# A change to a kernel

A Trainium2 kernel in Tile. Each change is traced through the code before it is run; then its result is given, and at the end why.

## The inputs

From the reference program:

~~~python
kernel_name = 'mk_gnn_resnorm_d2_gnn_r8_6564ee'
_drawn_inputs = setup_inputs
def setup_inputs(seed: int=0):
    np.random.seed(seed)
    _w = jnp.asarray
    def _rec_inputs():
        import jax
        import jax.numpy as jnp
        _gk = jax.random.key(seed)
        x = -0.000202 + 1 * jax.random.normal(jax.random.fold_in(_gk, 1), (12500, 256), jnp.float32)
        src = jax.random.randint(jax.random.fold_in(_gk, 2), (200000,), 0, 12500, jnp.int32)
        dst = jax.random.randint(jax.random.fold_in(_gk, 3), (200000,), 0, 12500, jnp.int32)
        _o = jnp.argsort(dst, stable=True)
        src = src[_o]
        dst = dst[_o]
        return (x, src, dst)
    x, src, dst = _rec_inputs()
    def _L0_gnn_setup():
        import jax, jax.numpy as jnp
        import numpy as np
        N_NODES = 3125
        N_EDGES = 50000
        D = 256
        key = jax.random.key(seed)
        k1, k2, k3, k4, k5 = jax.random.split(key, 5)
        feat = jax.random.normal(k1, (N_NODES, D), dtype=jnp.float32)
        src = jax.random.randint(k2, (N_EDGES,), 0, N_NODES, dtype=jnp.int32)
        dst = jax.random.randint(k3, (N_EDGES,), 0, N_NODES, dtype=jnp.int32)
        a = float(np.sqrt(6.0 / (D + D)))
        W1 = jax.random.uniform(k4, (D, D), minval=-a, maxval=a, dtype=jnp.float32)
        W2 = jax.random.uniform(k5, (D, D), minval=-a, maxval=a, dtype=jnp.float32)
        b = jnp.zeros((D,), dtype=jnp.float32)
        return {'feat': feat, 'W1': W1, 'W2': W2, 'b': b, 'src': src, 'dst': dst}
    _L0_gnn_all = _L0_gnn_setup()
    _L0_gnn_in = {k: v for k, v in _L0_gnn_all.items() if k in ('W1', 'W2', 'b')}
    del _L0_gnn_all
    def _L1_gnn_setup():
        import jax, jax.numpy as jnp
        import numpy as np
        N_NODES = 12500
        N_EDGES = 200000
        IN_DIM = 256
        OUT_DIM = 256
        key = jax.random.key(seed)
        k1, k2, k3 = jax.random.split(key, 3)
        x = jax.random.normal(k1, (N_NODES, IN_DIM), dtype=jnp.float32)
        limit = 0.1 * np.sqrt(6.0 / (IN_DIM + OUT_DIM))
        W = jax.random.uniform(k2, (OUT_DIM, IN_DIM), dtype=jnp.float32, minval=-limit, maxval=limit)
        b = jnp.zeros((OUT_DIM,), dtype=jnp.float32)
        edge_index = jax.random.randint(k3, (2, N_EDGES), 0, N_NODES, dtype=jnp.int64)
        return {'x': x, 'W': W, 'b': b, 'edge_index': edge_index}
    _L1_gnn_all = _L1_gnn_setup()
    _L1_gnn_in = {k: v for k, v in _L1_gnn_all.items() if k in ('W', 'b')}
    del _L1_gnn_all
    return {'x': x, 'src': src, 'dst': dst, 'L0_gnn_W1': _L0_gnn_in['W1'], 'L0_gnn_W2': _L0_gnn_in['W2'], 'L0_gnn_b': _L0_gnn_in['b'], 'L1_gnn_W': _L1_gnn_in['W'], 'L1_gnn_b': _L1_gnn_in['b']}
def setup_inputs(seed=0):
    import zlib
    import numpy as np
    out = dict(_drawn_inputs(seed))
    spreads = {'L0_gnn_b': (0.0, 0.8), 'L1_gnn_b': (0.0, 0.1)}
    factors = {'L0_gnn_W2': 3.893}
    for name, (base, spread) in spreads.items():
        noise = np.random.default_rng([zlib.crc32(name.encode()), seed]).standard_normal(out[name].shape)
        drawn = base * np.exp(spread * noise) if base else spread * noise
        out[name] = jnp.asarray(drawn.astype(out[name].dtype))
    for name, factor in factors.items():
        out[name] = (out[name] * factor).astype(out[name].dtype)
    return out
~~~

## The kernel

This version passes the check below. Parts that the changes do not touch are left out, as marked.

~~~python
from contextlib import ExitStack
import numpy as np
import concourse.bass as bass
import concourse.tile as tile
from concourse import mybir
from concourse._compat import with_exitstack
F32 = mybir.dt.float32
F16 = mybir.dt.float16
I32 = mybir.dt.int32
ALU = mybir.AluOpType
AF = mybir.ActivationFunctionType
AX = mybir.AxisListType
PS = bass.MemoryType.PSUM
DR = bass.MemoryType.DRAM
N = 12500
E = 200000
D = 256
P = 128
NT = (N + P - 1) // P
NPAD = NT * P
NCH = (E + P - 1) // P
NQ = (NCH + P - 1) // P
LOSC = 2048.0
BIG = 3.6e9
ECH = 125
EIT = E // ECH
HC = 100
SB = 5
NSA = 22
SMP = 32
DBG = {}
PTAB = (1, 4)
VTAB = ()
SEG = 4
NPIECE = 8
NBUILD = 11
LEAD = 5
DV1 = 0.12
DV2 = 0.45
ZSIG = 5.0
NP1 = 56
NP2 = 48
KS = 68
GB = 4
GU = 2
LAU = 5
WGRP = 0.6
WBUILD = 0.35
WBUILD0 = 0.8
WEXP = 0.3
SH1 = 0.0
SH2 = 0.0
PB = 4
PC = 18
PCAP = PC * P
NG = 25
NS = 32 * NT
def rows_of(t):
    return min(P, N - t * P)
def seg_windows():
    nn = SEG * P
# ... lines 62 to 67 left out
    for k in range(KS):
        e0, e1 = k * P, (k + 1) * P - 1
        lo = int(np.searchsorted(up[1:], e0, side="right"))
        hi = int(np.searchsorted(dn[:nn], e1, side="right")) - 1
        lo = max(0, min(lo, nn - 1))
        hi = max(lo, min(hi, nn - 1))
        win.append((lo // 32, hi // 32))
    return win
WIN = seg_windows()
MW = 32 * max(b - a + 1 for a, b in WIN)
FIRST, LAST = {}, {}
# ... lines 79 to 108 left out
def gnn_kernel(ctx, tc, x, src, dst, W1, W2, b0, W, b1, c_16, c_32, c_sel, c_tri, out):
    nc = tc.nc
    V, A, T_, G_ = nc.vector, nc.scalar, nc.tensor, nc.gpsimd
    cp = ctx.enter_context(tc.tile_pool(name="const", bufs=1))
    dp = ctx.enter_context(tc.tile_pool(name="dram", bufs=1, space=DR))
    tab1 = dp.tile([N, 2 * D], F16, name="tab1")
    tab2 = dp.tile([N, 2 * D], F16, name="tab2")
    x1d = dp.tile([N, D], F32, name="x1d")
    k16 = cp.tile([P, sum(w for _, w in C16)], F16, name="k16")
    nc.sync.dma_start(k16, c_16)
    k32 = cp.tile([P, sum(w for _, w in C32)], F32, name="k32")
# ... lines 120 to 133 left out
    ones = cp.tile([P, 1], F32, name="ones")
    V.memset(ones, 1.0)
    ones16 = cp.tile([P, 1], F16, name="ones16")
    V.memset(ones16, 1.0)
    w1s = cp.tile([P, 2, D], F32, name="w1s")
    w2s = cp.tile([P, 2, D], F32, name="w2s")
    wts = cp.tile([P, 2, D], F32, name="wts")
    b0s = cp.tile([P, D], F32, name="b0s")
    b1s = cp.tile([P, D], F32, name="b1s")
    NSEG = NP1 // SEG
    NPE = NT - NP2
    NPBT = (NPE + PB - 1) // PB
    srcI = cp.tile([P, NSEG * KS], I32, name="srcI")
    drelP = cp.tile([P, NSEG * KS, 2], F16, name="drelP")
    dslP = cp.tile([P, NPE, NG, 2], F16, name="dslP")
    ovS = cp.tile([P, NPBT], I32, name="ovS")
    ovD = cp.tile([P, NPBT, 2], F16, name="ovD")
    ssl = dp.tile([NPE, NT, 32], F16, name="ssl")
    starts = cp.tile([1, NT + NSEG], I32, name="starts")
    r = cp.tile([P, NT], F32, name="r")
    r2k = cp.tile([P, NT], F32, name="r2k")
    rlo = cp.tile([P, NT], F32, name="rlo")
    mask = cp.tile([P, NT], F32, name="mask")
    deg = cp.tile([P, NT], F32, name="deg")
    V.memset(deg, 0.0)
    rdeg = cp.tile([P, NT], F32, name="rdeg")
    bfac = cp.tile([P, NT], F32, name="bfac")
    eps = cp.tile([P, 1], F32, name="eps")
    V.memset(eps, 1e-5)
    mxs = cp.tile([P, NT], F32, name="mxs")
    V.memset(mxs, 0.0)
    bad = cp.tile([1, 1], I32, name="bad")
    TG = 7
    Tt = [cp.tile([P, min(TG, NT - t0), 2 * D], F16, name=f"T{t0}") for t0 in range(0, NT, TG)]
    V.memset(Tt[-1][64:, (NT - 1) % TG], 0.0)
    def trow(b):
        return Tt[b // TG][:, b % TG]
    def pairs(ap, g, h):
        return ap[:, :, None, :].to_broadcast([P, g, h, 2])
    def iot(ap, g, h):
        return ap.rearrange("p (h t) -> p h t", t=2)[:, None].to_broadcast([P, g, h, 2])
    def halves(ap):
        return ap.rearrange("p c (h t) -> p c h t", t=2)
    def xrow(b):
        return Tt[b // TG][:, b % TG].bitcast(F32)
    def load_x(t0):
        xt = Tt[t0 // TG].bitcast(F32)
        g = min(TG, NT - t0)
        gf = g if t0 + g < NT else g - 1
        nc.scalar.dma_start(xt[:, :gf], x[t0 * P:(t0 + gf) * P].rearrange("(g p) d -> p g d", p=P))
        if gf < g:
            nc.scalar.dma_start(xt[:N - (NT - 1) * P, gf], x[(NT - 1) * P:N])
    xgroups = list(range(0, NT, TG))
    with tc.tile_pool(name="p0", bufs=2) as p0, \
            tc.tile_pool(name="oh", bufs=2) as ohp, \
            tc.tile_pool(name="selp", bufs=1) as selp, \
            tc.tile_pool(name="p0ps", bufs=2, space=PS) as pp, \
            tc.tile_pool(name="dfps", bufs=3, space=PS) as dfp, \
            tc.tile_pool(name="hps", bufs=1, space=PS) as hp:
        sel = selp.tile([P, ECH, HC], F16, name="sel")
        for c0 in range(0, ECH, 25):
            nc.scalar.dma_start(sel[:ECH + 1, c0:c0 + 25].rearrange("p c h -> p (c h)"), c_sel[:, c0 * HC:(c0 + 25) * HC])
        wl = selp.tile([P, 2, D], F32, name="wl")
        dall = selp.tile([P, EIT], I32, name="dall")
        def side_loads():
            nc.scalar.dma_start(w1s, W1.rearrange("(k p) n -> p k n", p=P))
            nc.scalar.dma_start(w2s, W2.rearrange("(k p) n -> p k n", p=P))
            nc.scalar.dma_start(b0s, b0[None, :].to_broadcast([P, D]))
            nc.scalar.dma_start(b1s, b1[None, :].to_broadcast([P, D]))
            nc.scalar.dma_start(wl, W.rearrange("(o p) i -> p o i", p=P))
            nc.scalar.dma_start(dall[:ECH], dst.rearrange("(p c) -> p c", p=ECH))
        def side_work():
            for ib in range(2):
                wps = pp.tile([P, D], F32, name="wps", tag="tp")
# ... lines 208 to 211 left out
            dsm = selp.tile([P, ns], I32, name="dsm")
            V.tensor_single_scalar(dsm[:ECH], dall[:ECH].rearrange("p (a b) -> p a b", b=SMP)[:, :, 0], 7,
                                   op=ALU.logical_shift_right)
            dsf = selp.tile([P, ns, 2], F16, name="dsf")
            V.tensor_copy(dsf[:ECH], dsm[:ECH, :, None].to_broadcast([ECH, ns, 2]))
            cmp = selp.tile([P, ns, NT], F16, name="cmp")
            V.tensor_tensor(out=halves(cmp)[:ECH], in0=pairs(dsf, ns, NT // 2)[:ECH], in1=iot(iota16[:, :NT], ns, NT // 2)[:ECH],
                            op=ALU.is_lt)
            cps = hp.tile([1, NT], F32, name="cps")
            for i in range(ns):
                T_.matmul(cps, ones16[:ECH], cmp[:ECH, i], start=(i == 0), stop=(i == ns - 1))
            sf = selp.tile([1, NT], F32, name="sf")
# ... lines 224 to 228 left out
        hist = hp.tile([P, NT], F32, name="hist")
        hth = hp.tile([P, HC], F32, name="hth")
# ... lines 231 to 233 left out
        for q in range(nq):
            nr = min(ECH, EIT - q * ECH)
            e0 = q * ECH * ECH
            sl = p0.tile([P, ECH], I32, name="sl", bufs=4)
            nc.sync.dma_start(sl[:nr], src[e0:e0 + nr * ECH].rearrange("(c e) -> c e", e=ECH))
            hiI = p0.tile([P, ECH], I32, name="hiI")
            loI = p0.tile([P, ECH], I32, name="loI")
            V.tensor_single_scalar(hiI[:nr], sl[:nr], 7, op=ALU.logical_shift_right)
            V.tensor_single_scalar(loI[:nr], sl[:nr], 127, op=ALU.bitwise_and)
            hi = p0.tile([P, ECH], F16, name="hi")
            lo = p0.tile([P, ECH], F16, name="lo")
# ... lines 245 to 249 left out
            tp = pp.tile([P, 2, P], F16, name="tp", tag="tp")
# ... lines 251 to 253 left out
            lP = p0.tile([P, ECH, 2], F16, name="lP")
            V.tensor_copy(lP[:ECH, :nr], tp[:ECH, 0, :nr, None].to_broadcast([ECH, nr, 2]))
            if nd:
                hP = p0.tile([P, ECH, 2], F16, name="hP")
                V.tensor_copy(hP[:ECH, :nd], tp[:ECH, 1, na * SB:nr, None].to_broadcast([ECH, nd, 2]))
                ohh = ohp.tile([P, ECH - NSA * SB, NT], F16, name="ohh")
# ... lines 260 to 263 left out
            def ahead(sb):
                ohl = ohp.tile([P, SB, P], F16, name="ohl", bufs=5)
# ... lines 266 to 269 left out
                if sb < na:
                    df = dfp.tile([P, SB * HC], F32, name="df")
                    T_.matmul(df[:ECH], hi[:ECH + 1], sel[:ECH + 1, sb * SB:(sb + 1) * SB].rearrange("p c h -> p (c h)"),
                              start=True, stop=True)
                    th = ohp.tile([P, SB, HC], F16, name="th", bufs=4)
# ... lines 275 to 292 left out
        hd = selp.tile([P, NT], F32, name="hd")
        hcp = selp.tile([P, HC], F32, name="hcp")
# ... lines 295 to 302 left out
    def transposes(pool, dstt, srcs, R):
        ps = pool.tile([P, len(srcs) * 2, P], F32, name="zTp", tag="zm")
        for j, s in enumerate(srcs):
            for h in range(2):
                T_.transpose(ps[:, 2 * j + h, :R], s[:R, h * P:(h + 1) * P], ident[:R, :R])
        A.copy(dstt[:, :, :R], ps[:, :, :R])
    def drain(gen):
        try:
            while True:
                next(gen)
        except StopIteration as s_:
            return s_.value
    def ln_stats(np_, z, R):
        st = np_.tile([P, 6], F32, name="st")
        V.bn_stats(st[:R], z[:R])
        mv = np_.tile([P, 2], F32, name="mv")
        V.bn_aggr(mv[:R], st[:R])
        rs = np_.tile([P, 1], F32, name="rs")
        A.activation(rs[:R], mv[:R, 1:2], AF.Sqrt, bias=eps[:R])
        V.reciprocal(rs[:R], rs[:R])
        return mv, rs
    def node1(np_, zps, ops, xt, rS, mk, R):
        z1 = np_.tile([P, D], F32, name="z1")
        V.tensor_tensor(out=z1[:R], in0=xt[:R], in1=rS[:R], op=ALU.add)
        z2 = np_.tile([P, D], F32, name="z2")
        V.tensor_tensor(out=z2[:R], in0=xt[:R], in1=rS[:R], op=ALU.mult)
        yield
        zT = np_.tile([P, 4, P], F32, name="zT", tag="zT")
        transposes(zps, zT, [z1, z2], R)
        yield
        ops_ = ops.tile([P, D], F32, name="mm", tag="zm")
# ... lines 334 to 337 left out
        e = np_.tile([P, D], F32, name="e", tag="e")
# ... lines 339 to 341 left out
        sq = np_.tile([P, D], F16, name="sqe", tag="sqe")
        ss = np_.tile([P, 1], F32, name="ss")
# ... lines 344 to 348 left out
        z = np_.tile([P, D], F32, name="z", tag="z")
# ... lines 350 to 352 left out
    def node2(np_, zps, ops, x1t, S2, rd, bf, R):
        zT = np_.tile([P, 2, P], F32, name="zT2", tag="zT")
        transposes(zps, zT, [S2], R)
        yield
        mm = ops.tile([P, D], F32, name="mm", tag="zm")
# ... lines 358 to 360 left out
        u = np_.tile([P, D], F32, name="u", tag="z1")
        V.scalar_tensor_tensor(u[:R], b1s[:R], bf, x1t[:R], op0=ALU.mult, op1=ALU.add)
        z = np_.tile([P, D], F32, name="zz", tag="z")
# ... lines 364 to 366 left out
        o = np_.tile([P, D], F32, name="o", tag="z2")
        V.tensor_scalar(o[:R], z[:R], mv[:R, 0:1], rs[:R], op0=ALU.subtract, op1=ALU.mult)
        return o
    with tc.tile_pool(name="gath", bufs=8) as gp, tc.tile_pool(name="mp", bufs=10) as mp, \
            tc.tile_pool(name="noda", bufs=1) as npa, tc.tile_pool(name="nodb", bufs=1) as npb, \
            tc.tile_pool(name="one", bufs=1) as o1, \
            tc.tile_pool(name="two", bufs=2) as o2, \
            tc.tile_pool(name="gsb", bufs=3) as gsb, \
            tc.tile_pool(name="sps", bufs=2, space=PS) as sp, \
            tc.tile_pool(name="spe", bufs=1, space=PS) as spe, \
            tc.tile_pool(name="gps", bufs=3, space=PS) as gps, \
            tc.tile_pool(name="zps", bufs=1, space=PS) as zps, \
            tc.tile_pool(name="tps", bufs=1, space=PS) as tps:
        xts = {}
        def nload(lay, np_, t):
            R = rows_of(t)
            xt = np_.tile([P, D], F32, name="xt", tag="xt", bufs=2)
            nc.sync.dma_start(xt[:R], (x if lay == 0 else x1d)[t * P:t * P + R])
            xts[t] = xt
        def fn1(np_, t, S):
            R = rows_of(t)
            c = slice(t, t + 1)
            xt = xts.pop(t)
            sq = np_.tile([P, D], F16, name="sqx", tag="sqe")
            A.activation(sq[:R], xt[:R], AF.Square, accum_out=mxs[:R, t:t + 1])
            V.tensor_scalar(mask[:R, c], deg[:R, c], 0.5, None, op0=ALU.is_gt)
            sl = np_.tile([P, D], F32, name="slo", tag="e")
            A.activation(sl[:R], S[:R, D:], AF.Copy, scale=rlo[:R, c])
            rS = np_.tile([P, D], F32, name="rS", tag="z")
# ... lines 396 to 399 left out
            x1t = np_.tile([P, D], F32, name="x1t", tag="z2")
            V.tensor_scalar(x1t[:R], z[:R], mv[:R, 0:1], rs[:R], op0=ALU.subtract, op1=ALU.mult)
            row = np_.tile([P, 2, D], F16, name="row2")
            A.copy(row[:R, 0], x1t[:R])
            d = np_.tile([P, D], F32, name="dif", tag="z1")
# ... lines 405 to 408 left out
        def fn2(np_, t, S):
            R = rows_of(t)
# ... lines 411 to 415 left out
            sl = np_.tile([P, D], F32, name="slo2", tag="e")
            A.activation(sl[:R], S[:R, D:], AF.Copy, scale=1.0 / LOSC)
            S2 = np_.tile([P, D], F32, name="S2", tag="z")
# ... lines 419 to 423 left out
        def start_reg(i, top):
            if not chain:
                return nc.sync.value_load(starts[0:1, i:i + 1], min_val=0, max_val=top)
            with tc.issue_after(chain[-1].ins):
                return nc.sync.value_load(starts[0:1, i:i + 1], min_val=0, max_val=top)
        gens = {}
        def step(t):
            g = gens.get(t)
            if g is not None and next(g, 0) == 0:
                gens.pop(t)
        def begin(t, g):
            gens[t] = g
            step(t)
        def seg_prep(s):
            rv = start_reg(NT + s, E - KS * P)
            sl = o1.tile([P, P], I32, name="ssl_")
            dl = o1.tile([P, P], I32, name="sdl_")
            nc.sync.dma_start(sl[:KS], src[bass.ds(rv, KS * P)].rearrange("(c e) -> c e", e=P))
            chain.append(nc.sync.dma_start(dl[:KS], dst[bass.ds(rv, KS * P)].rearrange("(c e) -> c e", e=P)))
            sf = o1.tile([P, P], F32, name="ssf")
            A.copy(sf[:KS], sl[:KS])
            df = o1.tile([P, P], F16, name="sdf")
            V.tensor_scalar(df[:KS], dl[:KS], base[:KS], float(s * SEG * P), op0=ALU.subtract, op1=ALU.subtract)
            ps = tps.tile([P, P], F32, name="pt", tag="pt")
            T_.transpose(ps[:, :KS], sf[:KS], ident[:KS, :KS])
            V.tensor_copy(srcI[:, s * KS:(s + 1) * KS], ps[:, :KS])
            pd = tps.tile([P, P], F16, name="pd", tag="pt")
            T_.transpose(pd[:, :KS], df[:KS], ident16[:KS, :KS])
            V.tensor_copy(drelP[:, s * KS:(s + 1) * KS], pd[:, :KS, None].to_broadcast([P, KS, 2]))
        def pool_stream(lay, nseg):
# ... lines 454 to 456 left out
            def masks(s, b):
                k0 = b * GB
                c0 = s * KS + k0
                wb = 32 * max(WIN[k][1] - WIN[k][0] + 1 for k in range(k0, k0 + GB))
                m = mp.tile([P, GB, MW], F16, name="M")
                V.tensor_tensor(out=halves(m[:, :, :wb]), in0=iot(iota16[:, :wb], GB, wb // 2),
                                in1=pairs(drelP[:, c0:c0 + GB], GB, wb // 2), op=ALU.is_equal)
                M[s, b] = m
            def front(s, u):
                c0 = s * KS + u * GU
                rt = gp.tile([P, GU, 2 * D], F16, name="rowt")
                Rw[s, u] = rt
                for i in range(GU):
                    G_.indirect_dma_start(out=rt[:, i], out_offset=None, in_=tab[:, :],
                                          in_offset=bass.IndirectOffsetOnAxis(ap=srcI[:, c0 + i:c0 + i + 1], axis=0),
                                          bounds_check=N - 1, oob_is_err=False)
            def degs(s, i):
                t = s * SEG + i
                dg = tps.tile([P, 1], F32, name="dg", tag="pt")
                for blk in range(4 * i, 4 * i + 4):
                    for k in range(FIRST[blk], LAST[blk] + 1):
                        o = 32 * (blk - WIN[k][0])
                        T_.matmul(dg[32 * (blk % 4):32 * (blk % 4) + 32], M[s, k // GB][:, k % GB, o:o + 32], ones16,
                                  start=(k == FIRST[blk]), stop=(k == LAST[blk]))
                V.tensor_copy(deg[:, t:t + 1], dg)
            def back(s, u):
                for i in range(GU):
                    k = u * GU + i
                    for blk in range(WIN[k][0], WIN[k][1] + 1):
                        t, j = s * SEG + blk // 4, blk % 4
                        if t not in S:
                            S[t] = sp.tile([P, 2 * D], F32, name="S")
                            nload(lay, npb, t)
                        o = 32 * (blk - WIN[k][0])
                        T_.matmul(S[t][32 * j:32 * j + 32], M[s, k // GB][:, k % GB, o:o + 32], Rw[s, u][:, i],
                                  start=(k == FIRST[blk]), stop=(k == LAST[blk]))
            NU = KS // GU
            units = [(s, u) for s in range(nseg) for u in range(NU)]
            tile_last = [max(LAST[4 * i + j] for j in range(4)) // GU for i in range(SEG)]
            for n in range(len(units) + LAU):
                if n < len(units):
                    s, u = units[n]
                    if lay == 0 and u == NU // 2 and s + 1 < nseg:
                        L.append((0, lambda s=s: seg_prep(s + 1)))
                    if u % (GB // GU) == 0:
                        L.append((0, lambda s=s, b=u * GU // GB: masks(s, b)))
                    L.append((1, lambda s=s, u=u: front(s, u)))
                    if lay == 0:
                        for i in range(SEG):
                            if tile_last[i] == u:
                                L.append((0, lambda s=s, i=i: degs(s, i)))
                if n >= LAU:
                    s, u = units[n - LAU]
                    L.append((0, lambda s=s, u=u: back(s, u)))
                    for i in range(SEG):
                        if tile_last[i] == u:
                            L.append((0, lambda t=s * SEG + i: begin(t, fn(npb, t, S.pop(t)))))
                            pend += [s * SEG + i] * NPIECE
                    if pend:
                        L.append((0, lambda t=pend.pop(0): step(t)))
            L.extend((0, lambda t=t: step(t)) for t in pend)
            return L
        def bsize(pb):
            return min(PB, NPE - pb * PB)
        prep = {}
        def pe_load(pb):
            n = bsize(pb)
            sI = o2.tile([P, PB, PC], I32, name="psI")
            dI = o2.tile([P, PB, PC], I32, name="pdI")
            if n < PB:
                V.memset(sI, 0)
                V.memset(dI, 0)
            for i in range(n):
                t = NP2 + pb * PB + i
                rv = start_reg(t, E - PCAP)
                nc.sync.dma_start(sI[:, i], src[bass.ds(rv, PCAP)].rearrange("(p c) -> p c", c=PC))
                chain.append(nc.sync.dma_start(dI[:, i], dst[bass.ds(rv, PCAP)].rearrange("(p c) -> p c", c=PC)))
            prep[pb] = dict(s=sI, d=dI)
        def pe_prep(pb):
            t0 = NP2 + pb * PB
            q = prep[pb]
            n = bsize(pb)
            dl = o1.tile([P, PB, PC], F32, name="pdl")
            V.scalar_tensor_tensor(dl, q["d"], float(t0 * P), off, op0=ALU.subtract, op1=ALU.subtract)
            v = o1.tile([P, PB, PC], F32, name="pv")
            V.tensor_scalar(v, dl, 0.0, None, op0=ALU.is_ge)
            V.scalar_tensor_tensor(v, dl, 128.0, v, op0=ALU.is_lt, op1=ALU.mult)
            if n < PB:
                V.memset(v[:, n:], 0.0)
            hI = o1.tile([P, PB, PC], I32, name="phI")
            V.tensor_single_scalar(hI, q["s"], 7, op=ALU.logical_shift_right)
            bP = o2.tile([P, PB, PC, 2], F16, name="pbP")
            V.scalar_tensor_tensor(bP, v[:, :, :, None].to_broadcast([P, PB, PC, 2]), -512.0,
                                   hI[:, :, :, None].to_broadcast([P, PB, PC, 2]), op0=ALU.mult, op1=ALU.add)
            b16 = o2.tile([P, PB, PC], F16, name="pb16")
            V.tensor_copy(b16, bP[:, :, :, 0])
            lI = o1.tile([P, PB, PC], I32, name="plI")
            V.tensor_single_scalar(lI, q["s"], 127, op=ALU.bitwise_and)
            lP = o2.tile([P, PB, PC, 2], F16, name="plP")
            V.tensor_scalar(lP, lI[:, :, :, None].to_broadcast([P, PB, PC, 2]), 1.0, None, op0=ALU.add)
            dP = o2.tile([P, PB, PC, 2], F16, name="pdP")
            V.tensor_scalar(dP, dl[:, :, :, None].to_broadcast([P, PB, PC, 2]), 1.0, None, op0=ALU.add)
            code = o2.tile([P, PB, PC], F32, name="pcode")
            V.scalar_tensor_tensor(code, q["s"], 1024.0, dl, op0=ALU.mult, op1=ALU.add)
            V.scalar_tensor_tensor(code, code, 1.0, off, op0=ALU.add, op1=ALU.add)
            V.tensor_tensor(out=code, in0=code, in1=v, op=ALU.mult)
            rk = o2.tile([P, PB, PC], F32, name="prk")
            if n < PB:
                V.memset(rk, 0.0)
            q.update(b=bP, b16=b16, l=lP, dp=dP, code=code, rk=rk)
        def pe_build(pb, i):
            q = prep[pb]
            oh = o1.tile([P, PC, NT], F16, name="pohb")
            V.tensor_tensor(out=halves(oh[:, :, :NT]), in0=iot(iotab, PC, NT // 2), in1=pairs(q["b"][:, i], PC, NT // 2),
                            op=ALU.is_equal)
            pf = tps.tile([P, NT], F32, name="pf", tag="pt")
            for c in range(PC):
                T_.matmul(pf, triu16, oh[:, c, :NT], start=(c == 0), stop=(c == PC - 1))
            rs = o1.tile([P, PC], F32, name="prs")
            jk = o1.tile([P, NT], F16, name="pjk")
            for c in range(PC):
                if c % 3 == 0:
                    yield
                V.scalar_tensor_tensor(jk, pf, 1.0, oh[:, c, :NT], op0=ALU.mult, op1=ALU.mult, accum_out=rs[:, c:c + 1])
            yield
            eq = o1.tile([P, PC, PC], F16, name="peq")
            V.tensor_tensor(out=halves(eq), in0=iot(q["b16"][:, i], PC, PC // 2), in1=pairs(q["b"][:, i], PC, PC // 2),
                            op=ALU.is_equal)
            V.tensor_tensor(out=eq, in0=eq, in1=low, op=ALU.mult)
            wr = o1.tile([P, PC], F32, name="pwr")
            V.tensor_reduce(wr, eq, axis=AX.X, op=ALU.add)
            V.tensor_tensor(out=q["rk"][:, i], in0=wr, in1=rs, op=ALU.add)
            yield
            n = pb * PB + i
            rP = o1.tile([P, PC, 2], F16, name="prP")
            V.tensor_copy(rP, q["rk"][:, i, :, None].to_broadcast([P, PC, 2]))
            ohr = o1.tile([P, PC, 32], F16, name="pohr")
            V.tensor_tensor(out=halves(ohr), in0=iot(iota16[:, :32], PC, 16), in1=pairs(rP, PC, 16), op=ALU.is_equal)
            rh = o1.tile([P, PC, 64], F16, name="prh")
            V.tensor_tensor(out=halves(rh[:, :, :32]), in0=halves(ohr), in1=pairs(q["l"][:, i], PC, 16), op=ALU.mult)
            V.tensor_tensor(out=halves(rh[:, :, 32:]), in0=halves(ohr), in1=pairs(q["dp"][:, i], PC, 16), op=ALU.mult)
            yield
            sd = tps.tile([P, 64], F32, name="sd", tag="pt")
            for c in range(PC):
                T_.matmul(sd[:NT], oh[:, c, :NT], rh[:, c], start=(c == 0), stop=(c == PC - 1))
            s16 = o2.tile([P, 64], F16, name="ps16")
            A.copy(s16[:NT], sd[:NT])
            nc.sync.dma_start(ssl[n], s16[:NT, :32])
            yield
            dd = tps.tile([P, NG], F32, name="dd", tag="pt")
            for j in range(4):
                T_.matmul(dd[32 * j:32 * j + 32], s16[:NT, 32:], ej[:NT, j], start=True, stop=True)
            A.copy(dslP[:, n], dd[:, :, None].to_broadcast([P, NG, 2]))
        def pe_ovf(pb):
            q = prep[pb]
            sc = o1.tile([P, PB, PC], F32, name="psc")
            V.scalar_tensor_tensor(sc, q["rk"], 31.5, q["code"], op0=ALU.is_gt, op1=ALU.mult)
            m8 = o1.tile([P, 8], F32, name="pm8")
            V.max(out=m8, in_=sc.rearrange("p a b -> p (a b)"))
            pr = o1.tile([P, 8], F32, name="ppr")
            cn = o1.tile([P, 1], F32, name="pcn")
            c16 = o1.tile([P, 1], F16, name="pc16")
            V.tensor_scalar(pr, m8, 0.5, None, op0=ALU.is_gt)
            V.tensor_reduce(cn, pr, axis=AX.X, op=ALU.add)
            po = tps.tile([P, 1], F32, name="po", tag="pt")
            V.tensor_copy(c16, cn)
            T_.matmul(po, triu16, c16, start=True, stop=True)
            sb = o1.tile([P, 1], F32, name="psb")
            V.tensor_copy(sb, po)
            KO = 4
            pc = tps.tile([P, 1], F32, name="pc", tag="pt")
            for k in range(KO):
                oo = o1.tile([P, P], F32, name="poo")
                V.tensor_scalar(oo, iota16[:, :P], sb, float(k), op0=ALU.subtract, op1=ALU.is_equal)
                T_.matmul(pc, oo, m8[:, k:k + 1], start=(k == 0), stop=(k == KO - 1))
            ci = o1.tile([P, 1], I32, name="pci")
            V.tensor_scalar(ci, pc, 1.0, None, op0=ALU.subtract)
            cm = o1.tile([P, 1], I32, name="pcm")
            V.tensor_scalar(cm, pc, 1.0, 0.0, op0=ALU.subtract, op1=ALU.max)
            V.tensor_single_scalar(ovS[:, pb:pb + 1], cm, 10, op=ALU.logical_shift_right)
            V.tensor_single_scalar(cm, ci, 1023, op=ALU.bitwise_and)
            V.tensor_copy(ovD[:, pb], cm.to_broadcast([P, 2]))
            prep.pop(pb)
        ov = {}
        def ov_gather(lay, pb):
            g = o1.tile([P, 2 * D], F16, name="ovg")
            G_.indirect_dma_start(out=g, out_offset=None, in_=(tab1 if lay == 0 else tab2)[:, :],
                                  in_offset=bass.IndirectOffsetOnAxis(ap=ovS[:, pb:pb + 1], axis=0),
                                  bounds_check=N - 1, oob_is_err=False)
            m = o1.tile([P, 1, PB * P], F16, name="ovm")
            V.tensor_tensor(out=halves(m), in0=iot(iota16, 1, PB * P // 2), in1=pairs(ovD[:, pb:pb + 1], 1, PB * P // 2),
                            op=ALU.is_equal)
            ov[pb] = (g, m)
        ex = {}
        HG = ((0, 13), (13, NG))
        def expand(n, h):
            g0, g1 = HG[h]
            s0, s1 = P * g0, min(P * g1, NS)
            bc = o2.tile([P, 13 * P], F16, name="bc", bufs=3)
            nc.sync.dma_start(bc[:, :s1 - s0], ssl[n].rearrange("b r -> (b r)")[s0:s1][None, :].to_broadcast([P, s1 - s0]))
            V.tensor_scalar(bc[:, :s1 - s0], bc[:, :s1 - s0], pid1, None, op0=ALU.is_equal)
            od = o2.tile([P, 13, P], F16, name="od", bufs=2)
            V.tensor_tensor(out=halves(od[:, :g1 - g0]), in0=iot(iota1, g1 - g0, 64),
                            in1=pairs(dslP[:, n, g0:g1], g1 - g0, 64), op=ALU.is_equal)
            ex[n, h] = (bc, od)
        dgp = {}
        def pe_deg(n, h):
            pb, i = divmod(n, PB)
            t = NP2 + n
            bc, od = ex[n, h]
            g0, g1 = HG[h]
            if h == 0:
                dgp[n] = tps.tile([P, 2], F32, name="dg2", tag="pt")
            for g in range(g0, g1):
                K = min(P, (NT - 4 * g) * 32)
                T_.matmul(dgp[n][:, h:h + 1], od[:K, g - g0], ones16[:K], start=(g == g0), stop=(g == g1 - 1 and h == 0))
            if h == 1:
                T_.matmul(dgp[n][:, 1:2], ov[pb][1][:, 0, i * P:(i + 1) * P], ones16, start=False, stop=True)
                V.tensor_reduce(deg[:, t:t + 1], dgp.pop(n), axis=AX.X, op=ALU.add)
        cur = {}
        def group(lay, n, g, ei):
            h = int(g >= HG[1][0])
            bc, od = ex[n, h]
            g0 = HG[h][0]
            K = min(P, (NT - 4 * g) * 32)
            gp_ = gps.tile([P, 2 * D], F32, name="Gp")
            for j in range(4):
                b = 4 * g + j
                if b < NT:
                    T_.matmul(gp_[32 * j:32 * j + 32], bc[:, 32 * b - P * g0:32 * b - P * g0 + 32], trow(b), start=True, stop=True)
            gs = gsb.tile([P, 2 * D], F16, name="Gs")
            if ei:
                V.tensor_copy(gs[:K], gp_[:K])
            else:
                A.copy(gs[:K], gp_[:K])
            if g == 0:
                cur[n] = spe.tile([P, 2 * D], F32, name="Spe")
                nload(lay, npa, NP2 + n)
            T_.matmul(cur[n], od[:K, g - g0], gs[:K], start=(g == 0), stop=False)
        def finish(lay, n):
            pb, i = divmod(n, PB)
            g, m = ov[pb]
            S = cur.pop(n)
            T_.matmul(S, m[:, 0, i * P:(i + 1) * P], g, start=False, stop=True)
            begin(NP2 + n, (fn1 if lay == 0 else fn2)(npa, NP2 + n, S))
        builds = {}
        def bstep(n):
            g = builds.get(n)
            if g is None:
                g = builds[n] = pe_build(*divmod(n, PB))
            next(g, None)
        def pe_stream(lay, order, build, dvf):
            todo = []
            for n in order:
                f = []
                if n in build:
                    pb, i = divmod(n, PB)
                    if i == 0:
                        f += [(1, lambda pb=pb: pe_load(pb)), (1, lambda pb=pb: pe_prep(pb))]
                    f += [(WBUILD0 if n < order[0] + PB and lay == 0 else WBUILD, lambda n=n: bstep(n))] * NBUILD
                    if i == bsize(pb) - 1:
                        f.append((1, lambda pb=pb: pe_ovf(pb)))
                todo.append(f)
            first = min((k for k, f in enumerate(todo) if f), default=len(order))
            slot = [[] for _ in range(len(order) + 1)]
            for k, f in enumerate(todo):
                at = k - LEAD
                if first == 0 and k < PB:
                    at = -1 if k < 2 else 0
                slot[max(at + 1, 0 if k < 2 else 1)] += f
            def front(k):
                if k >= len(order):
                    return []
                n = order[k]
                pb, i = divmod(n, PB)
                f = [(0, lambda pb=pb: ov_gather(lay, pb))] if i == 0 and k else []
                for h in range(2):
                    f.append((WEXP, lambda n=n, h=h: expand(n, h)))
                return f
            def late(k):
                if lay or k >= len(order):
                    return []
                return [(0.4, lambda n=order[k], h=h: pe_deg(n, h)) for h in range(2)]
            pro = slot[0] + front(0)
            L = []
            for k, n in enumerate(order):
                gr = [(WGRP, lambda n=n, g=g: group(lay, n, g, int((g + 1) * dvf) > int(g * dvf))) for g in range(NG)]
                nd = [(0, lambda t=NP2 + order[k - 1]: step(t))] * NPIECE if k else []
                parts = [gr, front(k + 1), slot[k + 1], nd]
                L += merge(parts)
                if k == 0:
                    L += [(0, lambda pb=n // PB: ov_gather(lay, pb))]
                L += late(k) + [(0, lambda n=n: finish(lay, n))]
            L += [(0, lambda t=NP2 + order[-1]: step(t))] * NPIECE
            return pro, L
        def wmerge(sa, sb, shift):
            ta, tb = sum(w for w, _ in sa), sum(w for w, _ in sb)
            out_, i, j, pa, pb = [], 0, 0, 0.0, 0.0
            while i < len(sa) or j < len(sb):
                if j >= len(sb) or (i < len(sa) and pa / ta <= shift + pb / tb):
                    out_.append(sa[i][1])
                    pa += sa[i][0]
                    i += 1
                else:
                    out_.append(sb[j][1])
                    pb += sb[j][0]
                    j += 1
            return out_
        def merge(streams):
            out_, pos = [], [0] * len(streams)
            tot = sum(map(len, streams))
            for _ in range(tot):
                c = min((k for k in range(len(streams)) if pos[k] < len(streams[k])),
                        key=lambda k: (pos[k] + 0.5) / len(streams[k]))
                out_.append(streams[c][pos[c]])
                pos[c] += 1
            return out_
        def flags():
            fl = o1.tile([P, NT], F32, name="fl")
            V.tensor_scalar(fl, mxs, BIG, None, op0=ALU.is_lt)
            fs = o1.tile([P, 2], F32, name="fs")
# ... lines 778 to 783 left out
            fp = tps.tile([1, 2], F32, name="fp", tag="pt")
            T_.matmul(fp, ones, fs, start=True, stop=True)
            f2 = o1.tile([1, 2], F32, name="f2")
            V.tensor_scalar(f2[:, 0:1], fp[:, 0:1], P * NT - 0.5, None, op0=ALU.is_lt)
            V.tensor_scalar(f2[:, 1:2], fp[:, 1:2], float(E), None, op0=ALU.not_equal)
            V.tensor_tensor(out=bad, in0=f2[:, 0:1], in1=f2[:, 1:2], op=ALU.max)
        n1 = NP1 - NP2
        def table(t):
            R = rows_of(t)
            row = trow(t)
            y2 = gp.tile([P, GU, 2 * D], F16, name="rowt")[:, 0].bitcast(F32)
            if t % 7 in PTAB:
                G_.tensor_scalar(y2[:R], xrow(t)[:R], r2k[:R, t:t + 1], None, op0=ALU.mult)
            elif t % 7 in VTAB:
                V.tensor_scalar(y2[:R], xrow(t)[:R], r2k[:R, t:t + 1], None, op0=ALU.mult)
            else:
                A.activation(y2[:R], xrow(t)[:R], AF.Copy, scale=r2k[:R, t:t + 1])
            A.activation(row[:R, :D], y2[:R], AF.Copy, scale=1.0 / LOSC)
            V.scalar_tensor_tensor(row[:R, D:], row[:R, :D], -LOSC, y2[:R], op0=ALU.mult, op1=ALU.add)
            if t % TG == TG - 1 or t == NT - 1:
                ti = t // TG
                t0 = ti * TG
                g = t - t0 + 1 - int(R < P)
                nc.sync.dma_start(tab1[t0 * P:(t0 + g) * P].rearrange("(g p) d -> p g d", p=P), Tt[ti][:, :g])
                if R < P:
                    nc.sync.dma_start(tab1[t * P:t * P + R], row[:R])
        pro, rest = pe_stream(0, list(range(n1, NPE)), set(range(n1, NPE)), DV1)
        for f in merge([[lambda t=t: table(t) for t in range(NT)], [lambda: seg_prep(0)] + [f for _, f in pro]]):
            f()
        for f in wmerge(rest, pool_stream(0, NP1 // SEG), SH1):
            f()
        flags()
        for ti, t0 in enumerate(range(0, NT, TG)):
            g = min(TG, NT - t0)
            gf = g if t0 + g < NT else g - 1
            nc.sync.dma_start(Tt[ti][:, :gf], tab2[t0 * P:(t0 + gf) * P].rearrange("(g p) d -> p g d", p=P))
            if gf < g:
                nc.sync.dma_start(Tt[ti][:N - (NT - 1) * P, gf], tab2[(NT - 1) * P:N])
# ... lines 822 to 825 left out
def general_path(tc, nc, dp, cp, bad, x, src, dst, r, ident, c_tri, b0s, b1s, node1, node2, drain, out):
    C = D + 1
    ytab = dp.tile([N, C], F32, name="ytab")
    acc = dp.tile([N, C], F32, name="acc")
    rd = dp.tile([N, 1], F32, name="rd")
    flag = nc.values_load(bad[0:1, 0:1], min_val=0, max_val=1)
    NF = NT - 1
    with tc.If(flag > 0):
        with tc.tile_pool(name="f", bufs=1) as f, tc.tile_pool(name="fz", bufs=1, space=PS) as fz, \
                tc.tile_pool(name="fo", bufs=1, space=PS) as fo, tc.tile_pool(name="fq", bufs=1, space=PS) as fq:
            tri = f.tile([P, P], F32, name="tri")
            nc.sync.dma_start(tri, c_tri)
            for t in range(NT):
                R = rows_of(t)
                nc.sync.dma_start(rd[t * P:t * P + R], r[:R, t:t + 1])
            def each_tile(fn):
                with tc.For_i(0, NF * P, P) as o:
                    fn(o, P)
                fn(NF * P, N - NF * P)
            def sl(ap, o, R):
                return ap[bass.ds(o, R)] if not isinstance(o, int) else ap[o:o + R]
            def prep(o, R):
                xt = f.tile([P, D], F32, name="fx")
                nc.sync.dma_start(xt[:R], sl(x, o, R))
                rc = f.tile([P, 1], F32, name="frc")
                nc.sync.dma_start(rc[:R], sl(rd, o, R))
                y = f.tile([P, C], F32, name="fy")
                nc.vector.memset(y, 1.0)
                nc.vector.tensor_scalar(y[:R, :D], xt[:R], rc[:R], None, op0=ALU.mult)
                nc.sync.dma_start(sl(ytab, o, R), y[:R])
                clear(o, R)
            def clear(o, R):
                zr = f.tile([P, C], F32, name="fzr")
                nc.vector.memset(zr, 0.0)
                nc.sync.dma_start(sl(acc, o, R), zr[:R])
            def edges():
                with tc.For_i(0, E, ECH) as o:
                    si = f.tile([P, 1], I32, name="fsi")
                    di = f.tile([P, 1], I32, name="fdi")
                    nc.sync.dma_start(si[:ECH], src[bass.ds(o, ECH)].rearrange("(p o) -> p o", o=1))
                    nc.sync.dma_start(di[:ECH], dst[bass.ds(o, ECH)].rearrange("(p o) -> p o", o=1))
                    df = f.tile([P, 1], F32, name="fdf")
                    nc.vector.tensor_copy(df[:ECH], di[:ECH])
                    db = f.tile([P, P], F32, name="fdb")
                    nc.vector.tensor_copy(db[:ECH, :ECH], df[:ECH].to_broadcast([ECH, ECH]))
                    dT = fq.tile([P, P], F32, name="fdT")
                    nc.tensor.transpose(dT[:ECH, :ECH], db[:ECH, :ECH], ident[:ECH, :ECH])
                    A = f.tile([P, P], F32, name="fA")
                    nc.vector.tensor_scalar(A[:ECH, :ECH], dT[:ECH, :ECH], df[:ECH], None, op0=ALU.is_equal)
                    B = f.tile([P, P], F32, name="fB")
                    nc.vector.tensor_tensor(out=B[:ECH, :ECH], in0=A[:ECH, :ECH], in1=tri[:ECH, :ECH], op=ALU.mult)
                    cb = f.tile([P, 1], F32, name="fcb")
                    nc.vector.tensor_reduce(cb[:ECH], B[:ECH, :ECH], axis=AX.X, op=ALU.add)
                    wf = f.tile([P, 1], F32, name="fwf")
                    nc.vector.scalar_tensor_tensor(wf[:ECH], cb[:ECH], 65536.0, df[:ECH], op0=ALU.mult, op1=ALU.add)
                    wi = f.tile([P, 1], I32, name="fwi")
                    nc.vector.tensor_copy(wi[:ECH], wf[:ECH])
                    G = f.tile([P, C], F32, name="fG")
# ... lines 884 to 887 left out
                    cur = f.tile([P, C], F32, name="fcur")
# ... lines 889 to 892 left out
                    tot = fq.tile([P, C], F32, name="ftot")
                    nc.tensor.matmul(tot[:ECH], A[:ECH, :ECH], G[:ECH], start=True, stop=True)
                    nw = f.tile([P, C], F32, name="fnw")
# ... lines 896 to 899 left out
            def fin1(o, R):
                xt = f.tile([P, D], F32, name="fx")
                nc.sync.dma_start(xt[:R], sl(x, o, R))
                rc = f.tile([P, 1], F32, name="frc")
                nc.sync.dma_start(rc[:R], sl(rd, o, R))
                S = f.tile([P, C], F32, name="fS")
                nc.sync.dma_start(S[:R], sl(acc, o, R))
                mk = f.tile([P, 1], F32, name="fmk")
                nc.vector.tensor_scalar(mk[:R], S[:R, D:], 0.5, None, op0=ALU.is_gt)
                rS = f.tile([P, D], F32, name="frS")
                nc.vector.tensor_scalar(rS[:R], S[:R, :D], rc[:R], None, op0=ALU.mult)
                z, mv, rs = drain(node1(f, fz, fo, xt, rS, mk[:R], R))
                y = f.tile([P, C], F32, name="fy")
# ... lines 913 to 915 left out
            def fin2(o, R):
                xt = f.tile([P, C], F32, name="fx2")
                nc.sync.dma_start(xt[:R], sl(ytab, o, R))
                S = f.tile([P, C], F32, name="fS")
                nc.sync.dma_start(S[:R], sl(acc, o, R))
                g1 = f.tile([P, 1], F32, name="fg1")
                nc.vector.tensor_scalar(g1[:R], S[:R, D:], 1.0, None, op0=ALU.add)
                nc.vector.reciprocal(g1[:R], g1[:R])
                g2 = f.tile([P, 1], F32, name="fg2")
                nc.vector.tensor_tensor(out=g2[:R], in0=g1[:R], in1=S[:R, D:], op=ALU.mult)
                o_ = drain(node2(f, fz, fo, xt[:, :D], S, g1[:R], g2[:R], R))
                nc.sync.dma_start(sl(out, o, R), o_[:R])
# ... lines 928 to 933 left out
_INS = ["x", "src", "dst", "L0_gnn_W1", "L0_gnn_W2", "L0_gnn_b", "L1_gnn_W", "L1_gnn_b"]
_OUTS = [((N, D), "float32")]
def kernel(**inputs):
# ... lines 937 to 946 left out
    for name, a in arrays.items():
        args.append(nc.dram_tensor(name, a.shape, _mybir.dt.from_np(a.dtype), kind="ExternalInput").ap())
    for i, (shape, dtype) in enumerate(_OUTS):
        dt = _mybir.dt.from_np(np.dtype(dtype))
        args.append(nc.dram_tensor(f"out_{i}_dram", shape, dt, kind="ExternalOutput").ap())
# ... lines 952 to 957 left out
~~~

## The check

Each version is built for the chip and then run in the instruction-level simulator with its race detector on. The run must end, and the outputs must be finite and agree with the reference within bounds. A version can fail by a data race, a semaphore race, a deadlock, NaN or inf, wrong values, a read of memory that it has not written, or a refusal by the build. The simulator fills memory that was never written with NaN and refuses most reads of bytes that still belong to an earlier tile. Tile gives a tile its slot at its first write; tiles of one tag take their slots in the order in which the code first writes them, while other ready work may be reordered; a deadlock over slots is found when the kernel is built.

## Change 1, to the kernel above

~~~diff
--- before.py
+++ after.py
@@ -35,11 +35,11 @@
 NPIECE = 8
 NBUILD = 11
 LEAD = 5
-DV1 = 0.12
-DV2 = 0.45
+DV1 = 0.0
+DV2 = 0.3
 ZSIG = 5.0
-NP1 = 56
-NP2 = 48
+NP1 = 60
+NP2 = 52
 KS = 68
 GB = 4
 GU = 2
@@ -142,7 +142,16 @@
     b1s = cp.tile([P, D], F32, name="b1s")
     NSEG = NP1 // SEG
     NPE = NT - NP2
-    NPBT = (NPE + PB - 1) // PB
+    n1 = NP1 - NP2
+    batches = []
+    for lo_, hi_, head in ((0, n1, PB), (n1, NPE, 2)):
+        n = lo_
+        while n < hi_:
+            w = min(head if n == lo_ else PB, hi_ - n)
+            batches.append((n, w))
+            n += w
+    NPBT = len(batches)
+    where = {n0 + i: (pb, i) for pb, (n0, w) in enumerate(batches) for i in range(w)}
     srcI = cp.tile([P, NSEG * KS], I32, name="srcI")
     drelP = cp.tile([P, NSEG * KS, 2], F16, name="drelP")
     dslP = cp.tile([P, NPE, NG, 2], F16, name="dslP")
@@ -517,7 +526,7 @@
             L.extend((0, lambda t=t: step(t)) for t in pend)
             return L
         def bsize(pb):
-            return min(PB, NPE - pb * PB)
+            return batches[pb][1]
         prep = {}
         def pe_load(pb):
             n = bsize(pb)
@@ -527,13 +536,13 @@
                 V.memset(sI, 0)
                 V.memset(dI, 0)
             for i in range(n):
-                t = NP2 + pb * PB + i
+                t = NP2 + batches[pb][0] + i
                 rv = start_reg(t, E - PCAP)
                 nc.sync.dma_start(sI[:, i], src[bass.ds(rv, PCAP)].rearrange("(p c) -> p c", c=PC))
                 chain.append(nc.sync.dma_start(dI[:, i], dst[bass.ds(rv, PCAP)].rearrange("(p c) -> p c", c=PC)))
             prep[pb] = dict(s=sI, d=dI)
         def pe_prep(pb):
-            t0 = NP2 + pb * PB
+            t0 = NP2 + batches[pb][0]
             q = prep[pb]
             n = bsize(pb)
             dl = o1.tile([P, PB, PC], F32, name="pdl")
@@ -587,7 +596,7 @@
             V.tensor_reduce(wr, eq, axis=AX.X, op=ALU.add)
             V.tensor_tensor(out=q["rk"][:, i], in0=wr, in1=rs, op=ALU.add)
             yield
-            n = pb * PB + i
+            n = batches[pb][0] + i
             rP = o1.tile([P, PC, 2], F16, name="prP")
             V.tensor_copy(rP, q["rk"][:, i, :, None].to_broadcast([P, PC, 2]))
             ohr = o1.tile([P, PC, 32], F16, name="pohr")
@@ -661,7 +670,7 @@
             ex[n, h] = (bc, od)
         dgp = {}
         def pe_deg(n, h):
-            pb, i = divmod(n, PB)
+            pb, i = where[n]
             t = NP2 + n
             bc, od = ex[n, h]
             g0, g1 = HG[h]
@@ -694,7 +703,7 @@
                 nload(lay, npa, NP2 + n)
             T_.matmul(cur[n], od[:K, g - g0], gs[:K], start=(g == 0), stop=False)
         def finish(lay, n):
-            pb, i = divmod(n, PB)
+            pb, i = where[n]
             g, m = ov[pb]
             S = cur.pop(n)
             T_.matmul(S, m[:, 0, i * P:(i + 1) * P], g, start=False, stop=True)
@@ -703,17 +712,17 @@
         def bstep(n):
             g = builds.get(n)
             if g is None:
-                g = builds[n] = pe_build(*divmod(n, PB))
+                g = builds[n] = pe_build(*where[n])
             next(g, None)
         def pe_stream(lay, order, build, dvf):
             todo = []
             for n in order:
                 f = []
                 if n in build:
-                    pb, i = divmod(n, PB)
+                    pb, i = where[n]
                     if i == 0:
                         f += [(1, lambda pb=pb: pe_load(pb)), (1, lambda pb=pb: pe_prep(pb))]
-                    f += [(WBUILD0 if n < order[0] + PB and lay == 0 else WBUILD, lambda n=n: bstep(n))] * NBUILD
+                    f += [(WBUILD0 if n < order[0] + 8 and lay == 0 else WBUILD, lambda n=n: bstep(n))] * NBUILD
                     if i == bsize(pb) - 1:
                         f.append((1, lambda pb=pb: pe_ovf(pb)))
                 todo.append(f)
@@ -721,15 +730,15 @@
             slot = [[] for _ in range(len(order) + 1)]
             for k, f in enumerate(todo):
                 at = k - LEAD
-                if first == 0 and k < PB:
-                    at = -1 if k < 2 else 0
-                slot[max(at + 1, 0 if k < 2 else 1)] += f
+                if first == 0 and k < 8:
+                    at = k // 2 - 1
+                slot[at + 1] += f
             def front(k):
                 if k >= len(order):
                     return []
                 n = order[k]
-                pb, i = divmod(n, PB)
-                f = [(0, lambda pb=pb: ov_gather(lay, pb))] if i == 0 and k else []
+                pb, i = where[n]
+                f = []
                 for h in range(2):
                     f.append((WEXP, lambda n=n, h=h: expand(n, h)))
                 return f
@@ -742,10 +751,10 @@
             for k, n in enumerate(order):
                 gr = [(WGRP, lambda n=n, g=g: group(lay, n, g, int((g + 1) * dvf) > int(g * dvf))) for g in range(NG)]
                 nd = [(0, lambda t=NP2 + order[k - 1]: step(t))] * NPIECE if k else []
+                if where[n][1] == 0:
+                    L.append((0, lambda pb=where[n][0]: ov_gather(lay, pb)))
                 parts = [gr, front(k + 1), slot[k + 1], nd]
                 L += merge(parts)
-                if k == 0:
-                    L += [(0, lambda pb=n // PB: ov_gather(lay, pb))]
                 L += late(k) + [(0, lambda n=n: finish(lay, n))]
             L += [(0, lambda t=NP2 + order[-1]: step(t))] * NPIECE
             return pro, L
@@ -787,7 +796,6 @@
             V.tensor_scalar(f2[:, 0:1], fp[:, 0:1], P * NT - 0.5, None, op0=ALU.is_lt)
             V.tensor_scalar(f2[:, 1:2], fp[:, 1:2], float(E), None, op0=ALU.not_equal)
             V.tensor_tensor(out=bad, in0=f2[:, 0:1], in1=f2[:, 1:2], op=ALU.max)
-        n1 = NP1 - NP2
         def table(t):
             R = rows_of(t)
             row = trow(t)
~~~

### Trace

1. The hunks, in order.
 - Constants: DV1 0.12→0.0, DV2 0.45→0.3, NP1 56→60, NP2 48→52.
 - New list `batches`, dict `where` and an early `n1`; NPBT now counts batches (sizes of `ovS`, `ovD`).
 - `pe_load`, `pe_prep` and `pe_build` take the first tile of a batch from `batches[pb][0]`, and `bsize` returns `batches[pb][1]`.
 - `pe_deg`, `finish`, `bstep` and `pe_stream` take `(pb, i)` from `where[n]`.
 - `slot` rule: k<8 goes to `k // 2`; the clamp is gone. The WBUILD0 limit moves from PB to 8.
 - `ov_gather` leaves `front` and the tail of k==0, and moves to the head of each loop whose tile opens a batch. It touches o1 tags ovg and ovm.
 - The old `n1` line is removed.

2. Numbers. NT=98, so NPE=46, NSEG=15, n1=8. The loop gives (0,4),(4,4), then (8,2), then (10,4),(14,4),...,(42,4): 2+1+9=12, NPBT=12. Is every n in 0..45 in `where`? 8+2+36=46; the last batch covers 42..45. All are covered once. `n1` is assigned before its first use in the loop header.

3. Space. `srcI` grows from 14·68·4=3808 to 4080 bytes, and `drelP` likewise by 272. `dslP` falls from 50·25·4=5000 to 4600. `ovS` and `ovD` fall by 4 each, and `starts` grows by 4. The net is about +140 bytes per partition, before padding; the pools are unchanged. PSUM is 2+1+3+1+1=8 banks as before.

4. Tile split. Layer 0: the Pool stream has 60//4=15 segments, tiles 0..59; `list(range(n1, NPE))` is 8..45, tiles 60..97. Every tile gets its degree from one writer, so the sum tested against E in `flags` can still be reached. Segment 14 starts near edge 56·128·16=114688, well below the clamp E−KS·P=191296. Layer 1's split is tiles 0..51 and 52..97 if it follows NP2; 52 divides by SEG. How lines 224-228 fill `starts` for 15 segments, and the layer-1 call, are left out.

5. The batch of two. `pe_load(2)` memsets sI and dI to 0, then fills i=0,1 with DMAs. In `pe_prep`, `t0 = NP2 + 8 = 60` matches `t = NP2 + batches[pb][0] + i`. Do the unused columns leak? `V.memset(v[:, n:], 0.0)` zeroes them, `code` is multiplied by v, and `rk` is memset. dP there is near −8063, which is finite in fp16. The overflow code adds `off`, so its column is i·128 plus the local node, and `finish` reads `m[:, 0, i * P:(i + 1) * P]` with i from the same `where`. The numbering agrees, and unwritten bytes are not met.

6. Is a build complete before it is read? `pe_build` yields 6 times in the c loop, then after it, after rk, after rh and after the ssl DMA: 10 yields, 11 nexts, NBUILD=11. It ends inside its quota.

7. Layer 0 slots by hand.
 - k=0,1 (n=8,9) → slot[0]: load, prep, 22 steps, `pe_ovf(2)`. The prologue then runs `front(0)`, expanding 8.
 - Loop k=0: `ov_gather(2)` first. Does it read `ovS[:, 2]` before a write? `pe_ovf(2)` is in the prologue, so the column is written. The merge holds slot[1] = n=10,11 with `pe_load(3)`, and expands 9, already built.
 - Loop k=1: slot[2] = n=12,13 and `pe_ovf(3)`; it expands 10, built in loop 0.
 - Loop k=2 (n=10): `ov_gather(3)`, after `pe_ovf(3)`. slot[3] = n=14,15.
 - Loops 3,4: slot[4]=n 16, slot[5]=n 17 with `pe_ovf(4)`. `ov_gather(4)` comes at k=6.
 - Middle: the batch at n=18 (k=10..13) closes in slot[9], run in loop 8, before loop 10.
 - Last: k=37 (n=45) is slot[33], run in loop 32; the list has 39 entries and the last read is slot[38].
 
 Every `ssl[n]`, `dslP[:, n]` and `ovS` column is written before its reader.

8. Negative slot index. With `at = k - LEAD` and k<5, `slot[at+1]` can be slot[-4]. That requires first != 0. In layer 0 first is 0. Were layer 1 to begin with already built tiles, f there is empty and nothing is added to the wrong list.

9. Layer 1 order. If it began at n=0, batch (0,4) would close in slot[1], while `ov_gather(0)` would come at the head of k=0 and read `ovS[:, 0]` unwritten. If it begins at n1 and ends with 0..7, then n=0 is k=38: `pe_ovf(0)` sits at k=41, slot[37], loop 36, ahead of the gather in loop 38. The deciding call lies in lines 822-825, which are left out. The `min(... if f)` search for `first` and its default show that orders beginning with no build are expected, and the head of 2 sits on the range that starts at n1. This stays an open doubt, not a finding.

10. Single slots ovg and ovm. Does `ov_gather(3)` overwrite batch 2's tiles while they are needed? Their last readers are `pe_deg(9, 1)` and `finish(0, 9)`, both emitted in loop k=1, and the gather is emitted in loop k=2. Tile holds the first write until those matmuls release the slot. No reader emitted later is awaited, so no cycle forms here. The gather reads tab1 after all `table` calls in emission order; the same dependency tracking covers tab2.

11. Slots of od and pt. The `od` write for n+1 waits for `pe_deg(n, h)`, emitted later, which itself needs the single pt slot after the build tiles. Do those build tiles wait on that od write? `pe_build` reads prep tiles and constants only; `bc` and `od` are not among its inputs. Ready V work can therefore go ahead of the blocked write, and the chain drains. A prologue with `pe_ovf(2)` uses po and pc, each read by V straight after its matmuls.

12. DV1=0.0. `int((g + 1) * 0.0) > int(g * 0.0)` is false for all g, so every group takes `A.copy(gs[:K], gp_[:K])`. The Trainium skill gives ScalarE PSUM reads of any dtype, and the fp16 output goes to SBUF. With 0.3, g+1 reaches 25 and gives 7 vector copies. The `wmerge` totals `ta` and `tb` stay positive.

13. Weighing. The printed indices agree, and no printed read precedes its write. The riskiest new access is `ov_gather` at the head of a loop; `f.append((1, lambda pb=pb: pe_ovf(pb)))` in the prologue or in earlier slots closes it for layer 0. The remaining doubt is the unseen layer-1 order. The forecast is that the version passes.

Verdict before the run: it passes the check (chance of passing: 83 in 100).

### Result

The version passed the check.

## Why change 1 passed

A near version read memory that it had not written, or went out of bounds:

~~~text
RuntimeError: Attempt to read data for sbuf tensor ovS_79 (id: 18) accessed memory that's uninitialized
~~~

From that version to this one:

~~~diff
--- before.py
+++ after.py
@@ -36,9 +36,9 @@
 NBUILD = 11
 LEAD = 5
-DV1 = 0.12
-DV2 = 0.45
+DV1 = 0.0
+DV2 = 0.3
 ZSIG = 5.0
-NP1 = 56
-NP2 = 48
+NP1 = 60
+NP2 = 52
 KS = 68
 GB = 4
@@ -739,5 +739,5 @@
                 n = order[k]
                 pb, i = where[n]
-                f = [(0, lambda pb=pb: ov_gather(lay, pb))] if i == 0 else []
+                f = []
                 for h in range(2):
                     f.append((WEXP, lambda n=n, h=h: expand(n, h)))
@@ -752,4 +752,6 @@
                 gr = [(WGRP, lambda n=n, g=g: group(lay, n, g, int((g + 1) * dvf) > int(g * dvf))) for g in range(NG)]
                 nd = [(0, lambda t=NP2 + order[k - 1]: step(t))] * NPIECE if k else []
+                if where[n][1] == 0:
+                    L.append((0, lambda pb=where[n][0]: ov_gather(lay, pb)))
                 parts = [gr, front(k + 1), slot[k + 1], nd]
                 L += merge(parts)
~~~

The easiest place to break is the first batch of four after the new batch of two. Batch 3 is n=10..13. With `at = k // 2 - 1`, n=12 and n=13 (k=4, 5) fall into `slot[2]`, so `pe_ovf(3)`, which writes `ovS[:, 3]`, is the last of that slot's 23 entries.

`front(2)` and `slot[2]` are merged in loop k=1. In the near version `front` put `ov_gather` first whenever `i == 0`. `merge` orders entries by `(pos[k] + 0.5) / len(streams[k])`: the gather, first of three, ranks at about 0.17, and `pe_ovf(3)` at about 0.98. The gather was thus written before the column's only writer. The message, a read of uninitialized `ovS_79`, fits; that the column is 3 is likely, since no column is named.

Here `f = []`, and `if where[n][1] == 0: L.append(...)` puts the gather at the head of loop k=2, after the whole merge of loop k=1. Batch 2 is covered by `slot[0]`, which comes first in `pro`, and all of `pro` is emitted before `rest`.

The rule is from the code and the message: the writer must come earlier in emission order, because Tile can only order a read after writes already traced. The changed constants leave n1 at 8, so batch 3 is the same in both versions.

On a chip. No chip run of this version is shown, and a pass in the simulator leaves that open.

The trace in hindsight. The forecast was right. Step 7 decided it: it places `pe_ovf(3)` in `slot[2]`, run in loop k=1, and `ov_gather(3)` at loop k=2. It did not work out that a gather left in `front(2)` would be merged ahead of `pe_ovf(3)`. Recounted: 12 batches, 10 yields against 11 calls, about +140 bytes, 8 PSUM banks, and 39 slot entries.

Steps 8 and 9 rested on the left-out layer-1 call, and step 9 weighed two orders and left the choice open. The pass settles that this run met no unwritten `ovS` read in either layer; it does not print the order. It also settles, for this build, the slot-cycle questions of steps 10 and 11.

To carry over. When batch sizes or build slots change in a software pipeline whose streams are interleaved by fraction, recount for each batch whether its last build step falls in the same merge as its first reader. If both are in one merge, compare their fractional positions, because list order across streams protects nothing.
